# A change to a kernel

A Trainium2 kernel in raw Bass. Each change is traced through the code before it is run; then its result is given, and at the end why.

## The inputs

From the reference program:

~~~python
kernel_name = 'mk_vit_tower_d4_tok_img768_r4_8829eb'
~~~

The reference program's inputs, by name, type and shape:

~~~text
x: float32 [16, 96, 96, 3]
L0_tok_W: float32 [768, 192]
L0_tok_class_emb: float32 [1, 1, 192]
L0_tok_pos_emb: float32 [1, 37, 192]
L0_attn_g_mamba: float32 [192]
L0_attn_w_in: float32 [192, 768]
L0_attn_conv_w: float32 [384, 4]
L0_attn_conv_b: float32 [384]
L0_attn_w_xproj: float32 [384, 33]
L0_attn_w_dt: float32 [1, 384]
L0_attn_b_dt: float32 [384]
L0_attn_A_log: float32 [384, 16]
L0_attn_D_skip: float32 [384]
L0_attn_w_out: float32 [384, 192]
L0_attn_g_moe: float32 [192]
L0_attn_w_router: float32 [192, 8]
L0_attn_g_exp: float32 [8, 192]
L0_attn_w1: float32 [8, 192, 768]
L0_attn_w3: float32 [8, 192, 768]
L0_attn_w2: float32 [8, 768, 192]
L0_ffn_gate_w: float32 [8, 192]
L0_ffn_gate_b: float32 [8]
L0_ffn_w_fc: float32 [8, 768, 192]
L0_ffn_b_fc: float32 [8, 768]
L0_ffn_w_proj: float32 [8, 192, 768]
L0_ffn_b_proj: float32 [8, 192]
L1_attn_theta: float32 [96]
L1_attn_W_combine: float32 [192, 96]
L1_ffn_ln_w: float32 [192]
L1_ffn_w_router: float32 [192, 16]
L1_ffn_wi: float32 [16, 192, 768]
L1_ffn_wo: float32 [16, 768, 192]
L2_attn_norm1_w: float32 [192]
L2_attn_norm2_w: float32 [192]
L2_attn_wq: float32 [192, 512]
L2_attn_wk: float32 [192, 512]
L2_attn_wv: float32 [192, 192]
L2_attn_wo: float32 [192, 192]
L2_attn_bo: float32 [192]
L2_attn_u_param: float32 [8, 64]
L2_attn_v_param: float32 [8, 64]
L2_attn_w_pos: float32 [8, 64, 32]
L2_attn_w1: float32 [192, 384]
L2_attn_b1: float32 [384]
L2_attn_w2: float32 [384, 192]
L2_attn_b2: float32 [192]
L2_ffn_w_fc: float32 [192, 6144]
L2_ffn_w_proj: float32 [6144, 192]
L2_ffn_w_gate: float32 [192, 8]
L3_attn_w_qkv: float32 [576, 192]
L3_attn_b_qkv: float32 [576]
L3_attn_w_out: float32 [192, 192]
L3_attn_b_out: float32 [192]
L3_ffn_gate_w: float32 [192, 16]
L3_ffn_gate_b: float32 [16]
L3_ffn_fc1_w: float32 [16, 192, 384]
L3_ffn_fc1_b: float32 [16, 384]
L3_ffn_ln_w: float32 [16, 384]
L3_ffn_ln_b: float32 [16, 384]
L3_ffn_fc2_w: float32 [16, 384, 192]
L3_ffn_fc2_b: float32 [16, 192]
~~~

## The kernel

This version passes the check below. Parts that the changes do not touch are left out, as marked.

~~~python
from contextlib import ExitStack
import numpy as np
import concourse.bass as bass
from concourse import mybir
F32 = mybir.dt.float32
BF16 = mybir.dt.bfloat16
ALU = mybir.AluOpType
ACT = mybir.ActivationFunctionType
AX = mybir.AxisListType
B, T, D = 16, 37, 192
N = B * T
P = 128
NT = (N + P - 1) // P
ROWS = [min(P, N - P * t) for t in range(NT)]
FULL = sum(r == P for r in ROWS)
LASTROWS = ROWS[-1]
NPAD = NT * P
HF = N // 2
KD = D // 2
PATCH = 768
KP = PATCH // P
DI, DS, DCONV = 384, 16, 4
NC_I = DI // P
FF = 768
NCH = FF // P
FH = 384
NFH = FH // P
NEG = -1e30
BIG = 1.5 * 2 ** 30
ARENA, LATE = 28000, 19848
PAIRS = B // 2
R2 = 64 + T
EXPERTS = [8, 8, 16, 8, 16]
PICKS = [2, 2, 1, 2, 3]
CHUNKS = [NCH, NCH, NCH, NCH, NFH]
CPB = 3
BUFS = 4
NBLK = [(N * PICKS[j] - EXPERTS[j]) // P + EXPERTS[j] for j in range(4)] + [(N * 3 - 15) // P + 15 + NT]
FIRST = [sum(NBLK[0:j]) for j in range(5)]
COPIES = [2, 2, 1, 2, 4]
UP_DMAS, DOWN_DMAS = [3, 1, 1, 1, 2], [1, 2, 1, 1, 2]
UP_BANKS = [2, 2, 2, 2, 1]
EMPTY = 4096
QH = 12
LH, LDK, LDV = 8, 64, 24
NPOS = 32
NREL = 2 * T - 1
CONSTS = ["ident", "before", "steps128", "iota", "own_row", "tile_no", "shared_rows", "tok_onehot", "rev_iota", "head_mask12", "head_mask8", "khead12", "khead24", "rel_basis"]
def build(nc, io, out):
    with ExitStack() as ctx:
        def sb(name, shape, dtype=F32):
            return ctx.enter_context(nc.sbuf_tensor(name, shape, dtype))
        sems = {}
        def sem(name):
            if name not in sems:
                sems[name] = ctx.enter_context(nc.semaphore(name))
            return sems[name]
        X = sb("X", [P, NT, D])
        XN = sb("XN", [P, NT, D])
        XR = sb("XR", [P, NT, D])
        X2 = sb("X2", [P, NT, D])
        xT = sb("xT", [KD + 1, 2, N])
        xTg = sb("xTg", [KD, 2, 2, N])
        hT = sb("hT", [P, NCH, N])
        SIL = sb("SIL", [P, 2, N])
        out_rows = sb("out_rows", [P, BUFS, D])
        XGT = sb("XGT", [KD + 1, BUFS, 2, P])
        ECOLS = sb("ECOLS", [P, BUFS, 6])
        hstats = sb("hstats", [P, BUFS, 6])
        hwork = sb("hwork", [P, BUFS, 5])
        hmean = sb("hmean", [P, BUFS, 1])
        hvar = sb("hvar", [P, BUFS, 1])
        hrstd = sb("hrstd", [P, BUFS, 1])
        zeros = sb("zeros", [P, D])
        XIN = sb("XIN", [P, BUFS, D])
        stats = sb("stats", [P, NT, 6])
        meanvar = sb("meanvar", [P, NT, 2])
        var_eps = sb("var_eps", [P, NT])
# ... lines 79 to 115 left out
        before = sb("before", [P, P], BF16)
        ones = sb("ones", [P, P])
        ones_b = sb("ones_b", [P, P], BF16)
        MB = sb("picks_sum_b", [P, NT, 16], BF16)
        steps128 = sb("steps128", [P, NT])
        PH = ctx.enter_context(nc.psum_tensor("PH", [P, 4, 512], F32))
        PY = ctx.enter_context(nc.psum_tensor("PY", [P, 3, 512], F32))
        PG = ctx.enter_context(nc.psum_tensor("PG", [P, 512], F32))
        wide = [PH[:, 2 * c:2 * c + 2, :].rearrange("p a b -> p (a b)") for c in range(2)]
        def halves(buf, rows=P):
            return PH[0:rows, 2 * buf:2 * buf + 2, 0:HF]
# ... lines 127 to 218 left out
        NLOAD = [16 * sum(g == k for _, _, g in loads) for k in range(4)]
# ... lines 220 to 251 left out
        KM, _ = view(4 * NPAD, [4, B, 2 * T])
# ... lines 253 to 256 left out
        OT, b_ = view(b_, [2, N])
        amax, b_ = view(b_, [2, QH])
        asum, b_ = view(b_, [2, QH])
        arinv, b_ = view(b_, [2, QH])
        CX, b2 = view(b_, [3, N], rows=96)
        QV, b2 = view(b2, [3, N], rows=P)
        cth = sb("cth", [96, 4])
        assert b2 <= LATE and late[0] <= ARENA, (b2, late)
        QV8, c_ = view(4 * NPAD + 8 * N, [4, N])
        assert c_ == 4 * NPAD + 2 * B * 6 * T
        WR, _ = view(c_, [4, 2 * NREL])
        RSB = hT.rearrange("p a n -> p (a n)")[:, 0:2 * LH * NREL].rearrange("p (a n) -> p a n", a=2)
        w_up, w_down, YK, PLACE, EQ_BLK, IN_BLK = [], [], [], [], [], []
        for j in range(5):
            width = [2 * FF, FF, FF, FF, FH][j]
            v_, d_ = view(0, [BUFS, 2, width], rows=KD + 1)
            w_up.append(v_)
            v_, d_ = view(d_, [BUFS, CHUNKS[j], D])
            w_down.append(v_)
            kt_ = PICKS[j] * NT
            PLACE.append(arena[:, d_:d_ + kt_ * P // 2].bitcast(BF16).rearrange("p (q n) -> p q n", n=P))
            v_, e_ = view(d_ + kt_ * P // 2, [kt_, NBLK[j]])
            EQ_BLK.append(v_)
            IN_BLK.append(arena[:, e_:e_ + kt_ * NBLK[j]].bitcast(BF16).rearrange("p (q a b) -> p q a b", a=2, b=NBLK[j]))
            assert e_ + kt_ * NBLK[j] <= d_ + COPIES[j] * NT * D
            v_, d_ = view(d_, [COPIES[j], NT, D])
            YK.append(v_)
            assert d_ <= LATE
        HID = hT.rearrange("p a n -> p (a n)")[:, 0:BUFS * NCH * P].rearrange("p (s m n) -> p s m n", s=BUFS, m=NCH)
        HG, d_ = view(d_, [BUFS, FH])
        assert d_ <= LATE
        BELOW = arena[0:1, 0:NBLK[4] * 16].rearrange("p (b e) -> p b e", e=16)
        XD = nc.dram_tensor("moe_inputs", (4 * NPAD, D), F32, kind="Internal").ap()
        YD = nc.dram_tensor("moe_outputs", (4 * NPAD, D), F32, kind="Internal").ap()
        bc_dram = nc.dram_tensor("bc_rows", (2 * DS, N), F32, kind="Internal").ap()
        rel_dram = nc.dram_tensor("rel_scratch", (NPAD, LH * NREL), F32, kind="Internal").ap()
        block = ctx.enter_context(nc.Block())
        chain = {"v": 0}
        def link(v, ins):
            chain["v"] += 1
            ins.then_inc(sem("v_chain"), 1)
            v.wait_ge(sem("v_chain"), chain["v"])
        def blocks(eng, first, end, step, bufs=BUFS):
            groups = (end - first) // bufs
            if groups:
                with eng.Fori(0, groups) as i:
                    for k in range(bufs):
# ... lines 304 to 309 stand in the diff
            link(v, last)
            for t in range(NT):
                last = v.bn_aggr(meanvar[:, t, :], stats[:, t, :])
            link(v, last)
            if centred:
                v.tensor_scalar(var_eps[:], meanvar[:, :, 1], eps, None, ALU.add).then_inc(sem("var_ready"), 1)
            else:
                link(v, v.tensor_tensor(meansq[:], meanvar[:, :, 0], meanvar[:, :, 0], ALU.mult))
                v.scalar_tensor_tensor(var_eps[:], meansq[:], eps, meanvar[:, :, 1], ALU.add, ALU.add)\
                    .then_inc(sem("var_ready"), 1)
            v.wait_ge(sem("rstd_ready"), n + 1)
            for t in range(NT):
                if centred:
                    last = v.tensor_scalar(dst[:, t, :], src[:, t, :], meanvar[:, t, 0:1], rstd[:, t:t + 1],
                                           ALU.subtract, ALU.mult)
                else:
                    last = v.tensor_scalar(dst[:, t, :], src[:, t, :], rstd[:, t:t + 1], None, ALU.mult)
                last.then_inc(sem("normed"), 1)
        def norm_pool(p, n):
# ... lines 329 to 334 stand in the diff
                    last = pe.transpose(wide[c][0:KD, t * P:t * P + ROWS[t]], src[0:ROWS[t], t, c * KD:(c + 1) * KD],
                                        ident[0:ROWS[t], 0:ROWS[t]])
                    if t == NT - 1:
                        last.then_inc(sem("turned"), 1)
        def turn_v(v, m, g=None):
            v.wait_ge(sem("turned"), 2 * m + 1)
            if g is None:
                v.tensor_copy(xT[0:KD, 0, :], wide[0][0:KD, 0:N]).then_inc(sem("xT_v"), 1)
            else:
                v.tensor_scalar(xT[0:KD, 0, :], wide[0][0:KD, 0:N], g[:, 0:1], None, ALU.mult).then_inc(sem("xT_v"), 1)
        def turn_act(act, m, g=None):
            act.wait_ge(sem("turned"), 2 * m + 2)
            act.activation(xT[0:KD, 1, :], wide[1][0:KD, 0:N], ACT.Copy,
                           scale=1.0 if g is None else g[:, 1:2]).then_inc(sem("xT_a"), 1)
        def xT_ready(eng, m):
            eng.wait_ge(sem("xT_v"), m + 1)
            eng.wait_ge(sem("xT_a"), m + 1)
        def tokens_pe(pe):
            def token_mm(t, lhsT, rhs, start, stop):
                return pe.matmul(PY[:, t // 2, (t % 2) * D:(t % 2) * D + D], lhsT, rhs, start=start, stop=stop,
                                 skip_group_check=True)
            for k in range(KP):
                pe.wait_ge(sem(f"patches_in{k // 2}"), 16 * 2)
                for t in range(NT):
                    token_mm(t, patches[:, k, t * P:(t + 1) * P], tokW[:, k, :], k == 0 and t % 2 == 0, False)
            pe.wait_ge(sem("weights0"), NLOAD[0])
            for t in range(NT):
                last = token_mm(t, onehot[:, t * P:(t + 1) * P], postab[:, :], False, True)
            last.then_inc(sem("tokens_ready"), 1)
        def tokens_v(v):
            v.wait_ge(sem("tokens_ready"), 1)
            v.tensor_copy(before[:], before_f)
            v.tensor_copy(X[:, 0:FULL, :].rearrange("p (a b) d -> p a (b d)", b=2), PY[:, 0:FULL // 2, 0:2 * D])
            link(v, v.tensor_copy(X[:, NT - 1, :], PY[:, 2, 0:D]))
        def ysum(c):
            return halves(1 - c % 2)
        diag_D = XR.rearrange("p t d -> p (t d)")[:, 0:NC_I * P].rearrange("p (c n) -> p c n", n=P)
        DTP = [halves(1), halves(0), PY[:, 0:2, 0:HF]]
        def first_states(c, s):
            return c == 0 and isinstance(s, int) and s < 2
        def states(eng, c, end, step, bufs=2):
            if c > 0:
                blocks(eng, 0, end, step, bufs)
                return
            eng.wait_ge(sem("bc_in0"), 32)
            for s in range(2):
                step(s, s)
            blocks(eng, 2, DS // 2, step, bufs)
            eng.wait_ge(sem("bc_in1"), 32)
            blocks(eng, DS // 2, end, step, bufs)
        def mamba_sp(sp):
            sp.wait_ge(sem("params_moved"), 1)
            sp.dma_start(bc_dram, PAR[0:2 * DS, :]).then_inc(sem("bc_stored"), 16)
            sp.wait_ge(sem("bc_stored"), 16)
            for g in range(2):
                for first in (g * DS // 2, DS + g * DS // 2):
                    rows = bc_dram[first:first + DS // 2, :].unsqueeze(0).to_broadcast([P, DS // 2, N])
                    sp.dma_start(BC[:, first:first + DS // 2, :], rows).then_inc(sem(f"bc_in{g}"), 16)
        def mamba_pe(pe):
            turn_pe(pe, 0, 1, XR)
            xT_ready(pe, 0)
            for q in range(2 * NC_I):
                if q in (2, 3, 4):
                    pe.wait_ge(sem("xs_moved"), q - 1)
                if q == 5:
                    pe.wait_ge(sem("z_moved"), 1)
                for h in range(2):
                    for k in range(2):
                        last = pe.matmul(PH[:, 2 * (q % 2) + h, 0:HF], w_in[:, k, q * P:(q + 1) * P],
                                         xT[0:KD, k, h * HF:(h + 1) * HF], start=(k == 0), stop=(k == 1))
                last.then_inc(sem("xz_ready"), 1)
            pe.wait_ge(sem("z_moved"), 2)
            pe.wait_ge(sem("z_moved"), 3)
            pe.wait_ge(sem("xc_ready"), NC_I)
            for h in range(2):
                for c in range(NC_I):
                    last = pe.matmul(PH[0:33, h, 0:HF], w_xproj[:, c, :], XC[:, c, h * HF:(h + 1) * HF],
# ... lines 412 to 414 left out
            for c in range(NC_I):
                for h in range(2):
                    o = [PH[:, 2 + h, 0:HF], PH[:, h, 0:HF], PY[:, h, 0:HF]][c]
# ... lines 418 to 420 left out
            def mamba_out(c):
# ... lines 422 to 424 left out
                for t in range(NT):
                    last = pe.matmul(ytile(t), YT[:, c, t * P:t * P + ROWS[t]], w_out0[:, c, :],
                                     start=(c == 0 and t % 2 == 0), stop=(c == NC_I - 1), skip_group_check=True)
# ... lines 428 to 430 left out
            for c in range(NC_I):
# ... lines 432 to 436 left out
                for h in range(2):
                    pe.matmul(o[h], diag_D[:, c, :], XC[:, c, h * HF:(h + 1) * HF], start=True, stop=False,
                              skip_group_check=True)
                with pe.Fori(0, DS // 2) as i:
                    for k in range(2):
                        pe.wait_ge(sem("hc_ready"), i * 2 + (c * DS + k + 1))
                        for h in range(2):
                            last = pe.matmul(o[h], ident[:, :], HC[:, k, h * HF:(h + 1) * HF], start=False, stop=True,
                                             skip_group_check=True)
# ... lines 446 to 572 left out
        def gate_pe(pe, j, E, w, src, bias):
            for t in range(NT):
                for k in range(2):
                    kk = KD + 1 if bias and k == 1 else KD
                    last = pe.matmul(PG[0:ROWS[t], t * 16:t * 16 + E], src[0:kk, k, t * P:t * P + ROWS[t]],
                                     w[0:kk, k, :], start=(k == 0), stop=(k == 1), skip_group_check=True)
# ... lines 579 to 585 left out
        def gate_v(v, j, E, kind):
            pg = PG[:, 0:16 * NT].rearrange("p (t e) -> p t e", e=16)
            sc, wk_, eq = SC[:, :, 0:E], W1_[:, :, 0:E], EQ[:, :, 0:E]
            def over(ap):
                return ap.unsqueeze(2).to_broadcast([P, NT, E])
# ... lines 591 to 607 left out
            for r in range(picks):
# ... lines 609 to 611 left out
                link(v, v.tensor_tensor(eq, eq, rev[:, 0:E].unsqueeze(1).to_broadcast([P, NT, E]), ALU.mult))
# ... lines 613 to 618 left out
        def weights_v(v, j, E, kind):
            eq, picks = EQ[:, :, 0:E], PICKS[j]
            def over(ap):
                return ap.unsqueeze(2).to_broadcast([P, NT, E])
# ... lines 623 to 632 left out
                last = v.tensor_tensor(PW[:, 1, :], MX[:, 1, :], TOPV[:, 3, :], ALU.mult)
            else:
                last = v.tensor_copy(PW[:, 0:picks, :], MX[:, 0:picks, :])
            if j not in (1, 4):
                link(v, last)
                return
            link(v, last)
            weight = [PW[:, r, :] for r in range(picks)]
            comb = COMB[:, :, 0:E]
            last = v.tensor_tensor(comb, OH[:, 0, :, 0:E], over(weight[0]), ALU.mult)
            for r in range(1, picks):
                link(v, last)
                link(v, v.tensor_tensor(eq, OH[:, r, :, 0:E], over(weight[r]), ALU.mult))
                last = v.tensor_tensor(comb, comb, eq, ALU.add)
            if kind == SHARED_TOP3:
                link(v, last)
                last = v.tensor_scalar(COMB[:, :, 0:1], COMB[:, :, 0:1], 1.0, None, ALU.add)
            last.then_inc(sem("comb_ready"), 1)
        def outbias_pe(pe, n, j, E, bias):
            pe.wait_ge(sem("comb_ready"), n + 1)
            for t in range(NT):
                last = pe.transpose(wide[1][0:E, t * P:t * P + ROWS[t]], COMB[0:ROWS[t], t, 0:E],
                                    ident[0:ROWS[t], 0:ROWS[t]])
            last.then_inc(sem("comb_turned"), 1)
            pe.wait_ge(sem("combT_ready"), n + 1)
            for t in range(NT):
                last = pe.matmul(ytile(t), CT[0:E, t * P:t * P + ROWS[t]], bias[0:E, :], start=True, stop=True,
                                 skip_group_check=True)
            last.then_inc(sem("outbias"), 1)
            pe.wait_ge(sem("bias_added"), n + 1)
        def add_to(v, dst, other):
            for (ps, o), (_, d) in zip(per_tile_groups(other), per_tile_groups(dst)):
                last = v.tensor_tensor(d, ps, o, ALU.add)
            return last
        def outbias_v(v, n, E):
            v.wait_ge(sem("comb_turned"), n + 1)
            v.tensor_copy(CT[0:E, :], wide[1][0:E, 0:N]).then_inc(sem("combT_ready"), 1)
            v.wait_ge(sem("outbias"), n + 1)
            add_to(v, X, X).then_inc(sem("bias_added"), 1)
            v.wait_ge(sem("bias_added"), n + 1)
        def older(b, n):
            return not isinstance(b, int) or b >= n
        def arrived(eng, name, per, j, b, s):
            base = sum(16 * per[i] * ((NBLK[i] - s + BUFS - 1) // BUFS) for i in range(j))
            n = 16 * per[j]
            if isinstance(b, int):
                eng.wait_ge(sem(f"{name}{s}"), base + n * (b // BUFS + 1))
# ... lines 680 to 685 stand in the diff
            pe.matmul(pg[:, 0:FULL, 0:E], before[:], m[:, 0:FULL, 0:E], start=True, stop=False, skip_group_check=True)
            pe.matmul(pg[:, FULL, 0:E], before[0:LASTROWS, :], m[0:LASTROWS, FULL, 0:E], start=False, stop=False,
                      skip_group_check=True)
            for d in range(1, NT):
                pe.matmul(pg[:, d:NT, 0:E], ones_b[:], m[:, 0:NT - d, 0:E], start=False, stop=False, skip_group_check=True)
            for t in range(NT):
                last = pe.matmul(pg[:, NT, 0:E], ones_b[0:ROWS[t], :], m[0:ROWS[t], t, 0:E], start=False,
                                 stop=(t == NT - 1), skip_group_check=True)
            last.then_inc(sem("counted"), 1)
        def slots_v(v, j, E):
            K, nb = PICKS[j], NBLK[j]
            if K == 1:
                v.tensor_copy(MB[:, :, 0:E], OH[:, 0, :, 0:E]).then_inc(sem("picked"), 1)
            for r in range(1, K):
                a = OH[:, 0, :, 0:E] if r == 1 else MS[:, :, 0:E]
                last = v.tensor_tensor((MB if r == K - 1 else MS)[:, :, 0:E], a, OH[:, r, :, 0:E], ALU.add)
                if r == K - 1:
                    last.then_inc(sem("picked"), 1)
                else:
                    link(v, last)
            v.wait_ge(sem("counted"), j + 1)
            pg = PG[:, 0:16 * (NT + 1)].rearrange("p (t e) -> p t e", e=16)
            link(v, v.tensor_tensor(OVER[:, 0:E, :], pg[:, NT, 0:E].unsqueeze(2).to_broadcast([P, E, NT]),
                                    steps128[:].unsqueeze(1).to_broadcast([P, E, NT]), ALU.is_gt))
            link(v, v.tensor_reduce(nblk[:, 0:E], OVER[:, 0:E, :], AX.X, ALU.add))
            if j == 4:
                link(v, v.memset(nblk[:, 0:1], float(NT)))
            link(v, v.tensor_tensor_scan(blkend[:, 0:E], ones[:, 0:E], nblk[:, 0:E], 0.0, ALU.mult, ALU.add))
            v.tensor_tensor(BELOW[0:1, 0:nb, 0:E], blkend[0:1, 0:E].unsqueeze(1).to_broadcast([1, nb, E]),
                            iota[0:1, 0:nb].unsqueeze(2).to_broadcast([1, nb, E]), ALU.is_le)
            link(v, v.tensor_tensor(blkbase[:, 0:E], blkend[:, 0:E], nblk[:, 0:E], ALU.subtract))
            v.tensor_reduce(block_f[0:1, 0:nb], BELOW[0:1, 0:nb, 0:E], AX.X, ALU.add)
            link(v, v.scalar_tensor_tensor(RANK[:, :, 0:E], blkbase[:, 0:E].unsqueeze(1).to_broadcast([P, NT, E]),
                                           float(P), pg[:, 0:NT, 0:E], ALU.mult, ALU.add))
            v.tensor_scalar(block_e[0:1, 0:nb], block_f[0:1, 0:nb], float(E - 1), None, ALU.min)\
                .then_inc(sem("blocks_known"), 1)
            link(v, v.tensor_tensor(OHR[:, 0:K, :, 0:E], OH[:, 0:K, :, 0:E],
                                    RANK[:, :, 0:E].unsqueeze(1).to_broadcast([P, K, NT, E]), ALU.mult))
            link(v, v.tensor_reduce(slot_f[:, 0:K, :], OHR[:, 0:K, :, 0:E], AX.X, ALU.add))
            link(v, v.tensor_scalar(blk_f[:, 0:K, :], slot_f[:, 0:K, :], -63.5, BIG, ALU.add, ALU.add))
            v.scalar_tensor_tensor(place_f[:, 0:K, :], blk_f[:, 0:K, :], BIG, slot_f[:, 0:K, :],
                                   ALU.subtract, ALU.subtract)
            blk, tile = (a[:, 0:K, :].rearrange("p k t -> p (k t)").unsqueeze(2).to_broadcast([P, K * NT, nb])
                         for a in (blk_f, tile_no))
            link(v, v.tensor_tensor(EQ_BLK[j][:], blk_start[:, 0:nb].unsqueeze(1).to_broadcast([P, K * NT, nb]), blk,
                                    ALU.is_equal))
            v.tensor_tensor(IN_BLK[j][:, :, 0, :], EQ_BLK[j][:], tile, ALU.mult)
            v.tensor_scalar(IN_BLK[j][:, :, 1, :], EQ_BLK[j][:], own_row[:], None, ALU.mult)
            for r in range(K):
                for t in range(NT):
                    v.tensor_scalar(PLACE[j][:, r * NT + t, :], minus_iota[:], place_f[:, r, t:t + 1], None, ALU.is_equal)\
                        .then_inc(sem("placed"), 1)
            if j == 4:
                v.tensor_copy(rows_of_blk[:, 0:NT], shared_rows[:])
            v.wait_ge(sem("filled"), j + 1)
            lo = first_blk(j)
            link(v, v.tensor_scalar(low_part[:, lo:nb], PG[:, P + nb + lo:P + 2 * nb], float(EMPTY), None, ALU.add))
            v.scalar_tensor_tensor(rows_of_blk[:, lo:nb], PG[:, P + lo:P + nb], float(P), low_part[:, lo:nb],
                                   ALU.mult, ALU.add).then_inc(sem("rows_known"), 1)
        def first_blk(j):
            return NT if j == 4 else 0
        def fill_pe(pe, j):
            K, nb = PICKS[j], NBLK[j]
            for q in range(K * NT):
                pe.wait_ge(sem("placed"), NT * sum(PICKS[0:j]) + q + 1)
                n = ROWS[q % NT]
                last = pe.matmul(PG[:, P:P + 2 * nb], PLACE[j][0:n, q, :],
# ... lines 753 to 758 stand in the diff
            lag = 2 if j == 4 else 1
            def expert(b):
                return sp.value_load(block_e[0:1, bass.ds(b, 1)], min_val=0, max_val=EXPERTS[j] - 1)
            def load_cols(e, s, done):
                rows, n = io[f"m{j}_cols"].shape[1:]
                sp.dma_start(ECOLS[0:rows, s, 0:n], io[f"m{j}_cols"][bass.ds(e, 1)].rearrange("e p n -> (e p) n"))\
                    .then_inc(done, 16)
            def load_up(b, s):
                e = expert(b)
                if older(b, BUFS):
                    sp.wait_ge(sem(f"m{j}_up" if j else "m0_upb"), (b - (BUFS - 1)) * UP_BANKS[j])
                for name, at in ups:
                    n = io[name].shape[2]
                    sp.dma_start(WU[0:KD, s, :, at:at + n],
                                 io[name][bass.ds(e, 1)].rearrange("e (k p) n -> p (e k) n", p=KD))\
                        .then_inc(sem(f"up_in{s}"), 16)
                if j == 4:
                    sp.dma_start(WU[KD:KD + 1, s, 1, :], io["m4_up_b"][bass.ds(e, 1), :]).then_inc(sem(f"up_in{s}"), 16)
                if j == 0:
                    load_cols(e, s, sem(f"up_in{s}"))
            def load_down(b, s):
                e = expert(b)
                if older(b, BUFS):
                    sp.wait_ge(sem("down_ready"), (b - (BUFS - 1)) + FIRST[j])
                if j in (1, 4):
                    load_cols(e, s, sem(f"down_in{s}"))
                sp.dma_start(WD[:, s, :, :], io[f"m{j}_down"][bass.ds(e, 1)].rearrange("e (k p) n -> p (e k) n", p=P))\
                    .then_inc(sem(f"down_in{s}"), 16)
            def step(b, s):
                load_up(b, s)
                load_down(b - lag, (s - lag) % BUFS)
            sp.wait_ge(sem("normed"), NT * (n + 1))
            for r in range(COPIES[j]):
                sp.dma_start(XD[r * NPAD:(r + 1) * NPAD, :].rearrange("(t p) d -> p t d", p=P), src[:])\
                    .then_inc(sem("x_stored"), 16)
            sp.wait_ge(sem("blocks_known"), j + 1)
            for b in range(BUFS):
                if b == 1:
                    arrived(sp, "rows_in", [1] * 5, j, 0, 0)
                load_up(b, b)
                if b >= lag:
                    load_down(b - lag, b - lag)
            for b in range(BUFS, BUFS + lag):
                step(b, b % BUFS)
            blocks(sp, BUFS + lag, nb, step)
            for b in range(nb - lag, nb):
                load_down(b, b % BUFS)
# ... lines 806 to 886 left out
        def up_bank(pe, j, bank, s, at):
            for q in range(CPB):
                for c in range(2):
                    last = pe.matmul(PH[:, bank, q * P:(q + 1) * P], w_up[j][0:KD, s, c, at + q * P:at + (q + 1) * P],
                                     XGT[0:KD, s, c, :], start=(c == 0), stop=(c == 1), skip_group_check=True)
# ... lines 892 to 932 left out
        def experts_act(act, j, func, bias=False):
            def step(b, s):
                if bias:
                    arrived(act, "down_in", DOWN_DMAS, j, b, s)
                for h in range(2):
                    act.wait_ge(sem(f"m{j}_up"), b * 2 + (h + 1))
                    src = PH[:, 2 * (s % 2) + h, 0:CPB * P]
# ... lines 940 to 996 left out
        def moe0_act(act):
# ... lines 998 to 1000 left out
            def step(b, s):
                for h in range(2):
# ... lines 1003 to 1005 left out
                    act.activation(SIL[:, h, 0:CPB * P], PH[:, 2 * h, 0:CPB * P], ACT.Silu).then_inc(sem("m0_silu"), 1)
# ... lines 1007 to 1010 left out
        def moe0_v(v):
# ... lines 1012 to 1016 left out
            xT_ready(v, 1)
# ... lines 1018 to 1031 left out
            def products(b, s):
                for h in range(2):
                    v.wait_ge(sem("m0_upb"), b * 2 + (h + 1))
                    v.wait_ge(sem("m0_silu"), b * 2 + (h + 1))
                    v.tensor_tensor(HID[:, s, h * CPB:(h + 1) * CPB, :].rearrange("p m n -> p (m n)"),
                                    PH[:, 2 * h + 1, 0:CPB * P], SIL[:, h, 0:CPB * P], ALU.mult).then_inc(sem("m0_hid"), 1)
# ... lines 1038 to 1052 left out
        def moe1_pe(pe):
            turn_pe(pe, 2, 3, XN)
            xT_ready(pe, 2)
# ... lines 1056 to 1071 left out
        def moe2_pe(pe):
            turn_pe(pe, 4, 6, XR)
            xT_ready(pe, 4)
# ... lines 1075 to 1093 left out
        def moe3_pe(pe):
            turn_pe(pe, 7, 10, XN)
            xT_ready(pe, 7)
# ... lines 1097 to 1112 left out
        def m4_up(pe, b, s):
# ... lines 1114 to 1117 left out
            for c in range(2):
                kk = KD + c
                last = pe.matmul(PH[:, s % 2, 0:FH], XGT[0:kk, s, c, :], w_up[4][0:kk, s, c, :],
                                 start=(c == 0), stop=(c == 1))
            last.then_inc(sem("m4_up"), 1)
        def m4_turn(pe, b, s):
# ... lines 1124 to 1126 left out
            for m in range(NFH):
                last = pe.transpose(PH[:, 2 + s % 2, m * P:(m + 1) * P], HG[:, s, m * P:(m + 1) * P], ident[:, :])
# ... lines 1129 to 1149 left out
        def m4_hidden(v, b, s):
            arrived(v, "down_in", DOWN_DMAS, 4, b, s)
            v.wait_ge(sem("m4_turned"), b + 1)
            for m in range(NFH):
                last = v.tensor_scalar(HID[:, s, m, :], PH[:, 2 + s % 2, m * P:(m + 1) * P], ECOLS[:, s, m:m + 1],
                                       ECOLS[:, s, NFH + m:NFH + m + 1], ALU.mult, ALU.add)
            last.then_inc(sem("m4_hid"), 1)
        def moe4_pe(pe):
            turn_pe(pe, 9, 12, XN)
            xT_ready(pe, 9)
# ... lines 1160 to 1181 left out
        def moe4_act(act):
# ... lines 1183 to 1189 left out
            def gelu(b, s):
                act.wait_ge(sem("m4_up"), b + 1)
                act.activation(HG[:, s, :], PH[:, s % 2, 0:FH], ACT.Gelu).then_inc(sem("m4_gelu"), 1)
# ... lines 1193 to 1238 left out
        def scores_pe(pe, a, p):
            if p >= 2:
                pe.wait_ge(sem("at_sub"), 8 * a + p - 1)
            S = PH[:, p % 2, :]
            for s in range(2):
                b, r = 2 * p + s, rows_of(s)
                o = S[64 * s:64 * s + r, :]
                if a == 0:
                    last = pe.matmul(o[:, 0:QH * T], QT[0:96, 0, b * T:b * T + r],
                                     KB[0:96, :, :, :].rearrange("p c b n -> p (c b n)")[:, b * QH * T:(b + 1) * QH * T],
                                     start=True, stop=True, skip_group_check=True)
                elif a == 1:
                    for c in range(4):
                        last = pe.matmul(o[:, 2 * c * T:2 * (c + 1) * T], QT[:, c, b * T:b * T + r],
                                         KM[:, c, b, :], start=True, stop=True, skip_group_check=True)
                else:
                    for c in range(2):
                        last = pe.matmul(o[:, c * 6 * T:(c + 1) * 6 * T], QT[0:96, c, b * T:b * T + r],
                                         KB[0:96, c, b, :], start=True, stop=True, skip_group_check=True)
            last.then_inc(sem("at_scores"), 1)
        def values_pe(pe, a, p):
# ... lines 1260 to 1262 left out
            for s in range(2):
                b = 2 * p + s
                o = PY[0:hg * T, 2, s * D:s * D + w]
                if a == 0:
                    last = pe.matmul(o, REP(a, 0)[0:96, b, :], ident[0:96, 0:96], start=True, stop=True,
                                     skip_group_check=True)
                else:
                    for c in range(2):
                        w_ = wv[:, c, :] if a == 1 else wqkv[:, c, 2 * D:3 * D]
                        kk = KD + 1 if a == 2 and c == 1 else KD
                        last = pe.matmul(o, REP(a, c)[0:kk, b, :], w_[0:kk], start=(c == 0), stop=(c == 1),
                                         skip_group_check=True)
            last.then_inc(sem("at_values"), 1)
        def turn_probs_pe(pe, a, p):
# ... lines 1277 to 1280 left out
            for q in range(GROUPS):
                last = pe.transpose(PH[0:g, 2 + p % 2, q * P:q * P + R2], PM[0:R2, p % 2, q * g:(q + 1) * g],
                                    ident[0:R2, 0:R2])
            last.then_inc(sem("at_pt"), 1)
        def mix_pe(pe, a, p):
# ... lines 1286 to 1290 left out
            for q in range(GROUPS):
                last = pe.matmul(PY[0:R2, p % 2, 2 * q * w:2 * (q + 1) * w], PTS[0:g, p % 2, q * P:q * P + R2],
                                 VB[0:g, 2 * p:2 * p + 2, q * w:(q + 1) * w], start=True, stop=True, skip_group_check=True)
# ... lines 1294 to 1305 left out
        def repeat_act(act, a):
            for c in range(1 if a == 0 else 2):
                kk = KD + 1 if a == 2 and c == 1 else KD
                src = (QT[0:kk, 0, 0:N] if a == 0 else xT[0:kk, c, :]).rearrange("p (b j) -> p b j", j=T)
                act.activation(REP(a, c)[0:kk].rearrange("p b (g j) -> p b g j", j=T),
                               src.unsqueeze(2).to_broadcast([kk, B, HG_[a], T]), ACT.Copy).then_inc(sem("at_rep"), 1)
# ... lines 1312 to 1324 left out
        def pairs_v(v, a):
# ... lines 1326 to 1329 left out
            def over(ap, n):
                return ap.unsqueeze(2).to_broadcast([R2, H, n])
            for p in range(PAIRS + 2):
                if p < PAIRS:
                    v.wait_ge(sem("at_values"), 8 * a + p + 1)
                    for s in range(2):
                        last = v.tensor_tensor(
                            VB[0:hg * T, 2 * p + s, 0:H * dv].rearrange("p (g h d) -> p g h d", g=GROUPS, h=hg),
                            PY[0:hg * T, 2, s * D:s * D + H * dv].rearrange("p (g h d) -> p g h d", g=GROUPS, h=hg),
                            mask[:, :].unsqueeze(1).unsqueeze(3).to_broadcast([hg * T, GROUPS, hg, dv]), ALU.mult)
# ... lines 1340 to 1343 left out
                    S, M = PH[0:R2, p % 2, 0:H * T], PM[0:R2, p % 2, 0:H * T]
# ... lines 1345 to 1356 left out
                if 0 <= p - 2 < PAIRS:
# ... lines 1358 to 1363 left out
                    scale = arinv[0:R2, q % 2, 0:H].rearrange("p (g h) -> p g h", g=GROUPS).unsqueeze(3)\
                        .to_broadcast([R2, GROUPS, hg, dv])
# ... lines 1366 to 1369 left out
        def pairs_act(act, a):
            g, nc_ = HG_[a] * T, 1 if a == 0 else 2
            for p in range(PAIRS + 3):
# ... lines 1373 to 1376 left out
                if 0 <= p - 1 < PAIRS:
# ... lines 1378 to 1381 left out
                    act.activation(PTS[0:g, q % 2, :].rearrange("p (q r) -> p q r", q=GROUPS)[:, :, 0:R2],
                                   PH[0:g, 2 + q % 2, :].rearrange("p (q r) -> p q r", q=GROUPS)[:, :, 0:R2],
# ... lines 1384 to 1392 left out
        def project_pe(pe, a, w, bias):
            for t in range(NT):
                n = 1 if a == 0 else 2
                for c in range(n):
                    kk = KD + 1 if bias and c == 1 else KD
                    last = pe.matmul(ytile(t), OT[0:kk, c, t * P:t * P + ROWS[t]], w[0:kk, c, :] if n > 1 else w[:, :],
                                     start=(c == 0), stop=(c == n - 1), skip_group_check=True)
# ... lines 1400 to 1413 left out
        def cos_act(act):
# ... lines 1415 to 1418 left out
            repeat_act(act, 0)
            pairs_act(act, 0)
        def cos_v(v):
            norm_v(v, 4, X, XN, 1e-5, True)
            turn_v(v, 3)
            xT_ready(v, 3)
# ... lines 1425 to 1436 left out
            v.tensor_tensor(KB[0:96].rearrange("p c b n -> p (c b n)").rearrange("p (b h j) -> p b h j", b=B, h=QH),
                            QT[0:96, 0, 0:N].rearrange("p (b j) -> p b j", j=T).unsqueeze(2).to_broadcast([96, B, QH, T]),
                            khead12[:, :].unsqueeze(1).unsqueeze(3).to_broadcast([96, B, QH, T]), ALU.mult)\
# ... lines 1440 to 1445 left out
        def rel_pe(pe):
            turn_pe(pe, 5, 8, XR)
            xT_ready(pe, 5)
            for c in range(4):
                last = pe.matmul(PG[:, c * P:c * P + NREL], wposT[:, c * P:(c + 1) * P], basis[:, :], start=True, stop=True,
                                 skip_group_check=True)
            last.then_inc(sem("wr_ready"), 1)
            for q in range(8):
# ... lines 1454 to 1456 left out
                for h in range(2):
                    for k in range(2):
                        last = pe.matmul(PH[:, 2 * (q % 2) + h, 0:HF], w[:, k, c * P:(c + 1) * P],
# ... lines 1460 to 1462 left out
            for t in range(NT):
# ... lines 1464 to 1466 left out
                for c in range(4):
                    o = PH[0:ROWS[t], 2 * (t % 2) + c // 2, (c % 2) * 2 * NREL:(c % 2 + 1) * 2 * NREL]
                    last = pe.matmul(o, QV8[:, c, t * P:t * P + ROWS[t]], WR[:, c, :],
                                     start=True, stop=True, skip_group_check=True)
# ... lines 1471 to 1475 left out
            xT_ready(pe, 6)
            for m in range(NFH):
                if m >= 2:
                    pe.wait_ge(sem("ffn_hid"), m - 1)
                for h in range(2):
                    for c in range(2):
                        last = pe.matmul(PH[:, 2 * (m % 2) + h, 0:HF], fw1[:, c, m * P:(m + 1) * P],
                                         xT[0:KD, c, h * HF:(h + 1) * HF], start=(c == 0), stop=(c == 1))
                last.then_inc(sem("ffn_up"), 1)
            for m in range(NFH):
                pe.wait_ge(sem("ffn_hid"), m + 1)
                for t in range(NT):
                    pe.matmul(ytile(t), hT[:, m, t * P:t * P + ROWS[t]], fw2[:, m, :], start=(m == 0 and t % 2 == 0),
                              stop=False, skip_group_check=True)
            for t in range(NT):
                last = pe.matmul(ytile(t), ones_row[0:1, 0:ROWS[t]], fb2[0:1, :], start=False, stop=True,
                                 skip_group_check=True)
            last.then_inc(sem("ffn_out"), 1)
        def rel_act(act):
# ... lines 1495 to 1498 left out
            xT_ready(act, 5)
            repeat_act(act, 1)
# ... lines 1501 to 1505 left out
        def rel_v(v):
# ... lines 1507 to 1531 left out
            for t in range(NT):
                v.wait_ge(sem("rel_ready"), t + 1)
                if t >= 2:
                    v.wait_ge(sem(f"rel_out{t % 2}"), 16 * (t // 2))
                v.tensor_copy(RSB[0:ROWS[t], t % 2, :].rearrange("p (a n) -> p a n", a=2),
                              PH[0:ROWS[t], 2 * (t % 2):2 * (t % 2) + 2, 0:4 * NREL]).then_inc(sem("rel_moved"), 1)
            pairs_v(v, 1)
            v.wait_ge(sem("projected"), 2)
            link(v, add_to(v, X2, XN))
            norm_v(v, 9, X2, XR, 1e-5, False)
            link(v, v.tensor_tensor(X[:], X[:], X2[:], ALU.add))
            turn_v(v, 6, norm2_w)
            v.wait_ge(sem("ffn_out"), 1)
            link(v, add_to(v, X, X))
        def rel_sp(sp):
            for t in range(NT):
                sp.wait_ge(sem("rel_moved"), t + 1)
                sp.dma_start(rel_dram[t * P:t * P + ROWS[t], :], RSB[0:ROWS[t], t % 2, :]).then_inc(sem(f"rel_out{t % 2}"), 16)
            sp.wait_ge(sem("rel_out0"), 16 * 3)
            sp.wait_ge(sem("rel_out1"), 16 * 2)
            sp.wait_ge(sem("rel_clear"), 1)
            for b in range(B):
                src = bass.AP(tensor=rel_dram.tensor, offset=b * T * LH * NREL + T - 1,
                              ap=[[LH * NREL - 1, T], [NREL, LH], [1, T]])
                sp.dma_start(RB8[64 * (b % 2):64 * (b % 2) + T, b // 2, :].rearrange("p (h j) -> p h j", j=T), src)\
                    .then_inc(sem("rel_in"), 16)
        def plain_pe(pe):
            pe.wait_ge(sem("weights3"), NLOAD[3])
            turn_pe(pe, 8, 11, XN)
            xT_ready(pe, 8)
            for q in range(4):
                if q >= 2:
                    pe.wait_ge(sem("pqk_moved"), q - 1)
                for h in range(2):
                    for k in range(2):
                        last = pe.matmul(PH[0:96, 2 * (q % 2) + h, 0:HF], wqkv[0:KD, k, q * 96:(q + 1) * 96],
                                         xT[0:KD, k, h * HF:(h + 1) * HF], start=(k == 0), stop=(k == 1))
                last.then_inc(sem("pqk_ready"), 1)
            pe.wait_ge(sem("pqk_moved"), 3)
            pe.wait_ge(sem("pkeys_act"), 1)
            pairs_pe(pe, 2)
            project_pe(pe, 2, wo3, True)
        def key_rows(q):
            return halves(q % 2, 96).rearrange("p h (b j) -> p h b j", j=T)
        def head_keys(q, h):
            return KB[0:96, q - 2, :, h * T:(h + 1) * T].rearrange("p (h b) j -> p h b j", h=2)
# ... lines 1578 to 1590 stand in the diff
            turn_v(v, 8)
            v.memset(OT[KD:KD + 1, 1, :], 1.0)
            v.tensor_scalar(bk_head[:], khead24[:], bqk[:, 3:4], None, ALU.mult).then_inc(sem("bk_ready"), 1)
            for q in range(3):
                v.wait_ge(sem("pqk_ready"), q + 1)
                if q < 2:
                    last = v.tensor_scalar(two(QT[0:96, q, 0:N]), halves(q % 2, 96), bqk[:, q:q + 1], float(16) ** -0.5,
                                           ALU.add, ALU.mult)
                else:
                    for h in range(6):
                        last = v.tensor_scalar(head_keys(q, h), key_rows(q), bqk[:, q:q + 1], khead24[:, h:h + 1],
                                               ALU.add, ALU.mult)
                last.then_inc(sem("pqk_moved"), 1)
            pairs_v(v, 2)
            v.wait_ge(sem("projected"), 3)
            link(v, add_to(v, X, X))
        @block.sync
        def _(sp):
            for g in range(KP // 2):
                k = slice(2 * g, 2 * g + 2)
                sp.dma_start(patches[:, k, :], io["patches"][:, k, :]).then_inc(sem(f"patches_in{g}"), 16)
                sp.dma_start(tokW[:, k, :], kt("tokW", P, KP, D)[:, k, :]).then_inc(sem(f"patches_in{g}"), 16)
            def load_group(group):
                for dst, src, g in loads:
                    if g == group:
                        sp.dma_start(dst, src).then_inc(sem(f"weights{g}"), 16)
            for group in range(3):
                load_group(group)
            mamba_sp(sp)
            experts_sp(sp, 0, 2, XR, [("m0_w1", 0), ("m0_w3", FF)])
            load_group(3)
            experts_sp(sp, 1, 3, XN, [("m1_up", 0)])
            experts_sp(sp, 2, 6, XR, [("m2_up", 0)])
            rel_sp(sp)
            experts_sp(sp, 3, 10, XN, [("m3_up", 0)])
            experts_sp(sp, 4, 12, XN, [("m4_up", 0)])
            sp.wait_ge(sem("done"), 1)
            sp.dma_start(out[0:FULL * P, :].rearrange("(t p) d -> p t d", p=P), X[:, 0:FULL, :]).then_inc(sem("out_written"), 16)
            sp.dma_start(out[FULL * P:N, :], X[0:LASTROWS, FULL, :]).then_inc(sem("out_written"), 16)
            sp.wait_ge(sem("out_written"), 32)
        @block.tensor
        def _(pe):
            tokens_pe(pe)
            mamba_pe(pe)
            moe0_pe(pe)
            moe1_pe(pe)
            cos_pe(pe)
            moe2_pe(pe)
            rel_pe(pe)
            moe3_pe(pe)
            plain_pe(pe)
            moe4_pe(pe)
        @block.vector
        def _(v):
            v.memset(xT[KD:KD + 1, :, :], 1.0)
            v.memset(ones[:], 1.0)
            v.memset(ones_b[:], 1.0)
            v.memset(XIN[:], 0.0)
            v.memset(minus_half[:], -0.5)
            v.memset(X2[:, NT - 1, :], 0.0)
            link(v, v.memset(SC[:], 0.0))
            tokens_v(v)
            mamba_v(v)
            moe0_v(v)
            moe1_v(v)
            cos_v(v)
            moe2_v(v)
            rel_v(v)
            moe3_v(v)
            plain_v(v)
            moe4_v(v)
            v.memset(zeros[0:1, :], 0.0).then_inc(sem("done"), 1)
        @block.scalar
        def _(act):
            mamba_act(act)
            moe0_act(act)
            moe1_act(act)
            cos_act(act)
            moe2_act(act)
            rel_act(act)
            moe3_act(act)
            plain_act(act)
            moe4_act(act)
        @block.gpsimd
        def _(p):
            p.memset(zeros[:], 0.0).then_inc(sem("zeros"), 1)
            p.wait_ge(sem("zeros"), 1)
            p.dma_start(YD.rearrange("(b p) d -> p b d", p=P), zeros[:].unsqueeze(1).to_broadcast([P, 4 * NT, D]))\
                .then_inc(sem("zeroed"), 16)
            mamba_pool(p)
            norm_pool(p, 2)
            experts_pool(p, 0)
            norm_pool(p, 3)
            experts_pool(p, 1)
            norm_pool(p, 4)
            norm_pool(p, 5)
            norm_pool(p, 6)
            experts_pool(p, 2)
            norm_pool(p, 7)
            norm_pool(p, 8)
            norm_pool(p, 9)
            norm_pool(p, 10)
            experts_pool(p, 3)
            norm_pool(p, 11)
            norm_pool(p, 12)
            experts_pool(p, 4, lambda b, s: m4_rstd(p, b, s))
# ... lines 1697 to 1800 left out
~~~

## The check

Each version is built for the chip and then run in the instruction-level simulator with its race detector on. The run must end, and the outputs must be finite and agree with the reference within bounds. A version can fail by a data race, a semaphore race, a deadlock, NaN or inf, wrong values, a read of memory that it has not written, or a refusal by the build. The simulator fills memory that was never written with NaN and refuses most reads of bytes that still belong to an earlier tile.

## Change 1, to the kernel above

~~~diff
--- before.py
+++ after.py
@@ -304,6 +304,10 @@
                         step(i * bufs + (first + k), (first + k) % bufs)
             for b in range(first + groups * bufs, end):
                 step(b, b % bufs)
+        def keep_warm(pe, bank, n):
+            for _ in range(n):
+                pe.matmul(bank, ones_b[:], ones_b[:, 0:1].to_broadcast([P, 512]), start=True, stop=True,
+                          skip_group_check=True)
         def norm_v(v, n, src, dst, eps, centred):
             for t in range(NT):
                 last = v.bn_stats(stats[:, t, :], src[:, t, :])
@@ -329,6 +333,7 @@
             p.wait_ge(sem("var_ready"), n + 1)
             p.tensor_tensor(rstd[:], var_eps[:], minus_half[:], ALU.pow).then_inc(sem("rstd_ready"), 1)
         def turn_pe(pe, m, n, src):
+            keep_warm(pe, PH[:, 3, :], 30)
             for t in range(NT):
                 pe.wait_ge(sem("normed"), NT * n + t + 1)
                 for c in range(2):
@@ -680,6 +685,7 @@
             else:
                 eng.wait_ge(sem(f"{name}{s}"), (b - s) * (n // BUFS) + (base + n))
         def count_pe(pe, j, E):
+            keep_warm(pe, PH[:, 3, :], 12)
             pe.wait_ge(sem("picked"), j + 1)
             pg = PG[:, 0:16 * (NT + 1)].rearrange("p (t e) -> p t e", e=16)
             m = MB
@@ -753,6 +759,7 @@
                                  IN_BLK[j][0:n, q, :, :].rearrange("p a b -> p (a b)"), start=(q == 0),
                                  stop=(q == K * NT - 1))
             last.then_inc(sem("filled"), 1)
+            keep_warm(pe, PH[:, 3, :], 15)
         def experts_sp(sp, j, n, src, ups):
             nb, chunks = NBLK[j], CHUNKS[j]
             WU, WD = w_up[j], w_down[j]
@@ -1578,13 +1585,13 @@
         def plain_act(act):
             turn_act(act, 8)
             act.wait_ge(sem("bk_ready"), 1)
+            xT_ready(act, 8)
+            repeat_act(act, 2)
             act.wait_ge(sem("pqk_ready"), 4)
             for h in range(6):
                 last = act.activation(head_keys(3, h), key_rows(3), ACT.Identity, bias=bk_head[:, h:h + 1],
                                       scale=khead24[:, h:h + 1])
             last.then_inc(sem("pkeys_act"), 1)
-            xT_ready(act, 8)
-            repeat_act(act, 2)
             pairs_act(act, 2)
         def plain_v(v):
             norm_v(v, 11, X, XN, 1e-5, True)
~~~

### Trace

1. Hunks in order.
   - `keep_warm` is new: n matmuls into `bank`, with `ones_b[:]` stationary and `ones_b[:, 0:1].to_broadcast([P, 512])` moving.
   - `turn_pe` runs 30 of them into `PH[:, 3, :]` before its `normed` waits.
   - `count_pe` runs 12 before its `picked` wait.
   - `fill_pe` runs 15 after `filled`.
   - `plain_act` moves `xT_ready(act, 8)` and `repeat_act(act, 2)` ahead of the `pqk_ready` wait. This touches xT, REP and `at_rep`.

2. Legality of the new matmul. The stationary operand is [128,128] bf16 and the moving one is [128,512] bf16 with step 0. The output is 512 fp32, which is 2048 bytes and exactly one bank. The Trainium skill's PSUM page allows one matmul output up to one bank, so it fits. Both operands start at partition 0. With `start=True, stop=True` nothing accumulates, and only bits of bank 3 are cleared.

3. Who writes `ones_b` before its first read? The only printed writer is `v.memset(ones_b[:], 1.0)` in the vector block, the third instruction there. It carries no `then_inc`. The first increment behind it is `link(v, v.memset(SC[:], 0.0))`, on `v_chain`, and the printed wait on that semaphore is the vector engine's own.

4. Which read is first on the tensor queue? The queue runs `tokens_pe(pe)` and then `mamba_pe(pe)`, whose first line is `turn_pe(pe, 0, 1, XR)`. `turn_pe` now opens with `keep_warm`, ahead of `pe.wait_ge(sem("normed"), NT * n + t + 1)`, which for n = 1, t = 0 and NT = 5 would be 6. The matmuls therefore run before any `normed` wait.

5. Does anything in `tokens_pe` order the vector engine before PE? Its waits are `patches_in0..2` at 32 each and `weights0` at `NLOAD[0]`. All are incremented by DMAs from the sync queue. Before issuing those, sync runs the `patches`/`tokW` loop and `load_group(0)`, and neither shows a wait on the vector engine. `tokens_ready` goes from PE to vector, the wrong way. So by the printed lines no semaphore path leads from `memset(ones_b)` to these 30 reads. In time the memset most likely finishes while the patches load, but that is luck of timing and not an edge. The architecture page says engines run in parallel and synchronise only through semaphores.

6. Was this closed before the change? Among the printed lines, PE's use of `ones_b` was in `count_pe`, behind `pe.wait_ge(sem("picked"), j + 1)`. The vector engine increments `picked` far behind the memset, after links that follow it. The old reads were ordered and the new first read is not.

7. Could the output bank also clash at that first call? `tokens_v` copies from PY, not PH, and PH bank 3 has no earlier printed user. That place is clean.

8. `count_pe` and bank 3: `wide[1]` covers banks 2 and 3, and `turn_act` reads them. In `moe1_pe`, `xT_ready(pe, 2)` follows the turn and waits on `xT_a`, so that read is over before a later `count_pe`. For `outbias_pe`, `bias_added` follows the vector read of `wide[1]`. The placement of the calls inside the moe functions is left out.

9. `turn_pe` after an experts phase: `products` reads bank 3 at h = 1 and increments `m0_hid`. The down matmuls consume HID, though their waits are left out. In `rel_pe` the last table tile in banks 2 and 3 is t = 3, and its reader signals `rel_moved`. The pair phase follows, with its waits unprinted, so nothing definite is found here.

10. `fill_pe`: the warm matmuls come after `last.then_inc(sem("filled"), 1)` and touch only bank 3 of PH. `slots_v` reads PG, a different tensor. These are further writes on PE's own queue, and MATMULs complete in program order.

11. `plain_act`: does the moved repeat read finished data? `xT_ready(act, 8)` moves with it, and `repeat_act` for a = 2 reads only xT. Row KD of xT is the ones row set at the start. Could a cycle form? `pqk_ready` 4 needs `pqk_moved` 1 and 2, from the vector engine, which waits on PE and not on `at_rep`. PE's `pkeys_act` wait is met later by act. No cycle forms. REP's region is in left-out lines. `bk_ready` comes after `turn_v(v, 8)`, which needs PE past its earlier phases.

12. Weighing: the certain fault is the unordered pair of the `ones_b` memset on the vector engine and the first warm-up reads on PE. It stands on every schedule and is met first, early in the run. If the memset were late the read would find unwritten bytes, but the DMA waits make that unlikely. The forecast is a data race reported on `ones_b`.

Verdict before the run: it fails with a data race (chance of passing: 5 in 100).

### Result

The version failed with a data race.

~~~text
RaceCondition: Single-core race (core 0)
READ(ones_b) without proper synchronization with prior op WRITE(ones_b) which is DVE instruction #3, but this READ is only synchronized with DVE instructions through #0.
Prior Instruction I-5794 : DVE Memset out=[dt.bfloat16@ones_b_set:[[128, 128], [1, 128]]] mode=Const constant=16256 
Current Instruction I-2290 :  PE Matmult out=[dt.float32@PH_set+1536:[[2048, 128], [1, 512]]] in=[dt.bfloat16@ones_b_set:[[128, 128], [0, 512]], dt.bfloat16@ones_b_set:[[128, 128], [1, 128]]] start_tensor_calc=True stop_tensor_calc=True tile_size=(128, 128) tile_position=(0, 0) 
~~~

## Trying a fix

Steps 3 to 5 found this fault. DVE instruction #3 is `v.memset(ones_b[:], 1.0)`; the PE read is the first `keep_warm` matmul, into PH bank 3 (offset 1536), synchronized only through #0. A repair needs an edge from that memset to the first `turn_pe`.

~~~diff
--- before.py
+++ after.py
@@ -397,4 +397,5 @@
                     sp.dma_start(BC[:, first:first + DS // 2, :], rows).then_inc(sem(f"bc_in{g}"), 16)
         def mamba_pe(pe):
+            pe.wait_ge(sem("ones_set"), 1)
             turn_pe(pe, 0, 1, XR)
             xT_ready(pe, 0)
@@ -1652,5 +1653,5 @@
             v.memset(xT[KD:KD + 1, :, :], 1.0)
             v.memset(ones[:], 1.0)
-            v.memset(ones_b[:], 1.0)
+            v.memset(ones_b[:], 1.0).then_inc(sem("ones_set"), 1)
             v.memset(XIN[:], 0.0)
             v.memset(minus_half[:], -0.5)
~~~

The memset's own increment orders it before every warm-up read, since later reads follow on the same queue. The vector engine waits for nothing before that memset, so no cycle forms. The patch costs one semaphore. A hidden second fault could be an unfinished reader of PH bank 3 or the moved `repeat_act` meeting live bytes, but the printed waits point to neither, so passing is likely. Chance of passing: 86 in 100.

The patched version passed the check.

The run confirms that the one edge cures the race with all warm-up matmuls and the `plain_act` reorder kept; the patched version was not run on a chip. The check also accepted the later bank 3 writes, though no hunk was tested alone. The wait stands after `tokens_pe` and holds PE only until the memset ends. `tokens_pe` could carry it too, before or after its matmuls.

## Why change 1 failed

An operand written on one engine and read on another needs a semaphore path from that write to the earliest read. The Trainium skill's architecture page gives the rule: engines synchronise only through semaphores. Before the change, the printed reads stood in `count_pe` behind `pe.wait_ge(sem("picked"), j + 1)`.

On a chip the product is never used: transposes and `start=(k == 0)` matmuls rewrite what is later read from bank 3, so early garbage would likely leave the output unharmed.

The trace in hindsight. The forecast was right, and by the true cause. Steps 3 to 5 decided it.

Steps 8 and 9 leaned on left-out lines for the later bank 3 uses, and step 11 on the unseen region of REP. The patched version issues every warm matmul with its count of 30, 12 or 15 and keeps the `plain_act` reorder, and it passed. So the check found no race in those places either; the chip is not run.

To carry over. When filler matmuls are put ahead of an engine's existing waits, check that their operands' writer on another engine is ordered before the earliest new read, since the wait that covered the old reads may come later.
